# A change to a kernel

A Trainium2 kernel in raw Bass. Each change is traced through the code before it is run; then its result is given, and at the end why.

## The inputs

From the reference program:

~~~python
kernel_name = 'mk_sandwich_d2_jaxref_r4_246f1c'
~~~

The reference program's inputs, by name, type and shape:

~~~text
L0_attn_x: float32 [8, 1024, 256]
L0_attn_W_dq: float32 [256, 64]
L0_attn_W_uq: float32 [64, 256]
L0_attn_W_dkv: float32 [256, 64]
L0_attn_W_uk: float32 [64, 256]
L0_attn_W_uv: float32 [64, 256]
L0_attn_W_o: float32 [256, 256]
L0_ffn_fast_b: float32 [16, 16]
L0_ffn_w_fc: float32 [1024, 256]
L0_ffn_w_proj: float32 [256, 1024]
L0_ffn_u: float32 [1024, 16]
L0_ffn_v: float32 [16, 256]
L0_ffn_gate: float32 []
L1_attn_Wq: float32 [256, 256]
L1_attn_Wk: float32 [256, 256]
L1_attn_Wv: float32 [256, 256]
L1_attn_Wo: float32 [256, 256]
L1_attn_gamma: float32 [16]
L1_attn_beta: float32 [16]
L1_ffn_weight: float32 [256, 256]
L1_ffn_ln_gamma: float32 [256]
L1_ffn_ln_beta: float32 [256]
~~~

## The kernel

This version passes the check below. Parts that the changes do not touch are left out, as marked.

~~~python
from contextlib import ExitStack
import concourse.bass as bass
from concourse import mybir
F32 = mybir.dt.float32
BF16 = mybir.dt.bfloat16
ALU = mybir.AluOpType
ACT = mybir.ActivationFunctionType
AX = mybir.AxisListType
P = 128
EPS = 1e-5
EPS_IN = 1e-3
NEG = -3.0e38
PARTS = 3
Q_STACK = (0, 0, 1, 0, 1, 2)
K_STACK = (0, 1, 0, 2, 1, 0)
STACK = 16 * len(Q_STACK)
class Sizes:
    def __init__(self, x, w_dq, w_fc):
        self.B, self.S, self.D = x.shape
# ... lines 20 to 23 left out
        self.DC = self.D // P
        self.HC = self.HID // P
        self.TILES = self.B * self.S // P
        self.G = 4
        self.GT = self.G * P
        self.HPU = 4
        self.UPB = self.H // self.HPU
# ... lines 31 to 51 left out
class Resident:
    def __init__(self, nc, ctx, z):
# ... lines 54 to 56 left out
        self.ident = sb("ident", [P, P])
# ... lines 58 to 63 left out
        self.w_uv = sb("w_uv", [P, z.D])
# ... lines 65 to 68 left out
        self.w_qkv = sb("w_qkv", [P, z.DC, 3 * z.D])
# ... lines 70 to 77 left out
        self.bank = [self.psum[:, i, :] for i in range(8)]
        self.alone = ctx.enter_context(nc.semaphore("alone"))
        self.qk_dram = nc.dram_tensor("qk_parts", [PARTS, 2, z.B * z.D, z.S], BF16, kind="Internal").ap()
        self.v_dram = nc.dram_tensor("values", [z.UNITS, z.S, P], F32, kind="Internal").ap()
# ... lines 82 to 84 left out
def sems(nc, *names):
    return [nc.alloc_semaphore(n) for n in names]
# ... lines 87 to 89 left out
def statistics(m, dve, tiles, raw, mv, raw_done, mv_ready, n):
    for t, tile in enumerate(tiles):
        last = dve.bn_stats(raw[:, t, :], tile)
    last.then_inc(raw_done, 1)
    wait_alone(dve, raw_done, n + 1, m.alone)
    for t in range(len(tiles)):
        last = dve.bn_aggr(mv[:, t, :], raw[:, t, :])
    last.then_inc(mv_ready, 1)
def deviation(act, mv, sd, eps, mv_ready, sd_ready, n, credit=0, scale=1.0):
    act.wait_ge(mv_ready, n + 1 + credit)
    act.activation(sd[:, :], mv[:, :, 1], ACT.Sqrt, bias=eps[:, 0:1], scale=scale).then_inc(sd_ready, 1)
def inverse(dve, sd, rs, sd_ready, rs_ready, n):
    dve.wait_ge(sd_ready, n + 1)
    dve.reciprocal(rs[:, :], sd[:, :]).then_inc(rs_ready, 1)
    dve.wait_ge(rs_ready, n + 1)
def normalise(dve, out, tiles, mv, rs):
    for t, tile in enumerate(tiles):
        last = dve.tensor_scalar(out[:, t, :], tile, mv[:, t, 0:1], rs[:, t:t + 1], ALU.subtract, ALU.mult)
    return last
def turn_group(pe, z, banks, src, ident):
    for c in range(z.DC):
        for t in range(z.G):
            last = pe.transpose(banks[c][:, t * P:(t + 1) * P], src[:, t, c * P:(c + 1) * P], ident[:, :])
    return last
def staggered(eng, groups, ahead, behind, behind_first=False):
    for u in range(2):
        ahead(0, u)
    with eng.Fori(0, groups // 2 - 1) as i:
        for u in range(2):
            if behind_first:
                behind(i, u)
            ahead(i + 1, u)
            if not behind_first:
                behind(i, u)
    for u in range(2):
        behind(groups // 2 - 1, u)
def three_stages(eng, groups, order):
    rounds = groups // 2
    def round_of(i, has_last, has_now, has_next):
        for u in range(2):
            order(lambda fn: fn(i - 1, u) if has_last else None, lambda fn: fn(i, u) if has_now else None,
                  lambda fn: fn(i + 1, u) if has_next else None)
    round_of(-1, False, False, True)
    round_of(0, False, True, True)
    with eng.Fori(1, rounds - 1) as i:
        round_of(i, True, True, True)
    round_of(rounds - 1, True, True, False)
    round_of(rounds, True, False, False)
def of_group(z, x, n):
    return [x[:, bass.ds(n * z.G + t, 1), :] for t in range(z.G)]
def weights_pass(nc, z, m, a):
    with ExitStack() as ctx:
# ... lines 142 to 165 left out
        (loaded, ident_zero, ident_ready, zeros_ready, step, pe_step, drained, total_ready, total_in) = sems(
# ... lines 167 to 192 left out
        def _(pool):
            pool.memset(m.ident[:, :], 0.0).then_inc(ident_zero, 1)
# ... lines 195 to 200 left out
            pool.partition_all_reduce(total[:, :], sums[:, z.HC + z.DC:], P,
                                      bass.bass_isa.ReduceOp.add).then_inc(total_ready, 1)
# ... lines 203 to 205 left out
        def _(dve):
# ... lines 207 to 227 left out
            for name, w, dst, rows, width, at in ((T_FC, fc, fc_w, z.HC, z.D, 0),
                                                  (T_PROJ, proj, proj_w, z.DC, z.HID, z.HC)):
                view = neg[:, :].rearrange("p (r w) -> p r w", r=rows)
                for r in range(rows):
                    k = at + r
# ... lines 233 to 259 left out
            for n, (c, k) in enumerate((c, k) for c in range(z.DC) for k in range(z.HID // 512)):
# ... lines 261 to 266 left out
            for w in range(4):
                dst = m.w_qkv[:, :, w * z.D:(w + 1) * z.D] if w < 3 else m.wo1[:, :, :]
                take("qkv", lambda: dve.tensor_copy(dst, m.bank[w][:, :].rearrange("p (c n) -> p c n", c=z.DC)))
            for c in range(z.DC):
                view = m.w_qkv[:, c, 0:2 * z.D].rearrange("p (h f) -> p h f", f=z.DK)
# ... lines 272 to 276 left out
        def _(pe):
            pe.wait_ge(loaded, 16 * len(loads))
            pe.wait_ge(ident_ready, 2)
            pe.transpose(m.bank[0][0:rank, 0:rank], fast[:, :], m.ident[0:rank, 0:rank]).then_inc(pe_step, 1)
            pe.wait_ge(drained, pe_done["fast_t"])
            pe.matmul(m.bank[1][0:rank, 0:z.D], fast_t[:, :], v[:, :], start=True, stop=True).then_inc(pe_step, 1)
            for k in range(2):
                for t in range(4):
                    last = pe.transpose(m.bank[2 + k][0:rank, t * P:(t + 1) * P], u[:, 4 * k + t, :], m.ident[:, :])
# ... lines 286 to 289 left out
            for c in range(z.DC):
                for k in range(z.HID // 512):
                    for t in range(4):
                        last = pe.transpose(m.bank[4][:, t * P:(t + 1) * P],
                                            fc_w[:, 4 * k + t, c * P:(c + 1) * P], m.ident[:, :])
# ... lines 295 to 299 left out
            for g in range(z.HC // 2):
                if g >= 2:
                    pe.wait_ge(drained, done + g - 1)
                for j in range(2):
                    for c in range(z.DC):
                        col = j * z.D + c * P
                        last = pe.transpose(m.bank[6 + g % 2][:, col:col + P],
                                            proj_w[:, c, (2 * g + j) * P:(2 * g + j + 1) * P], m.ident[:, :])
                last.then_inc(pe_step, 1)
            for w in range(4):
                src = qkv[:, w, :, :] if w < 3 else wo[:, :, :]
                for c in range(z.DC):
                    for o in range(z.DC):
                        col = c * z.D + o * P
                        last = pe.transpose(m.bank[w][:, col:col + P], src[:, o, c * P:(c + 1) * P], m.ident[:, :])
                last.then_inc(pe_step, 1)
def latent_pass(nc, z, m, a):
    G, DC, GROUPS = z.G, z.DC, z.TILES // z.G
    xg = a["L0_attn_x"].rearrange("b s d -> (b s) d").rearrange("(n p) d -> p n d", p=P)
    with ExitStack() as ctx:
        def sb(name, shape, dt=F32):
            return [ctx.enter_context(nc.sbuf_tensor(f"l_{name}{u}", shape, dt)) for u in range(2)]
        raw, mv, sd, rs = sb("raw", [P, G, 6]), sb("mv", [P, G, 2]), sb("sd", [P, G]), sb("rs", [P, G])
        xn, xt, ct = sb("xn", [P, G, z.D]), sb("xt", [P, DC, z.GT]), sb("ct", [P, z.GT])
        parts, rest = sb("parts", [P, PARTS, 4, z.GT], BF16), sb("rest", [P, 4, z.GT])
        vx = sb("vx", [P, G, z.H, 32])
        x_loaded = sems(nc, "l_x_loaded0", "l_x_loaded1")
        stored = sems(nc, "l_stored0", "l_stored1")
        (raw_done, mv_ready, sd_ready, rs_ready, xn_ready, turned, xt_ready, c_ready, ct_ready, qk_ready,
         high_done, rest_done, mid_done, low_done, v_ready, vx_ready, ones_ready) = sems(
# ... lines 330 to 333 left out
        T0, CB, QK0, VB = 0, 2, 3, 7
        STORED = 16 * (PARTS * 4 + G)
        @block.sync
        def _(sp):
            for u in range(2):
                sp.sem_inc(stored[u], STORED)
            def load(i, u):
                n = 2 * i + u
                sp.wait_ge(mv_ready, n + 1)
                sp.dma_start(m.x[:, bass.ts(n, G), :], xg[:, bass.ts(n, G), :]).then_inc(x_loaded[u], 16)
            def store(i, u):
                n = 2 * i + u
                sp.wait_ge(vx_ready, 2 * n + 3)
                for t in range(G):
                    at = u * z.GT + t * P
                    sp.dma_start(m.v_dram[bass.ts(i, z.UPB), at:at + P, :].rearrange("g p k -> p g k"),
                                 vx[u][:, t, :, :].rearrange("p (g h) k -> p g (h k)", g=z.UPB)).then_inc(stored[u], 16)
                sp.wait_ge(low_done, n + 3)
                store_parts(sp, z, m, parts[u], stored[u], i, u)
            staggered(sp, GROUPS, load, store)
            for u in range(2):
                sp.wait_ge(stored[u], STORED * (GROUPS // 2 + 1))
        @block.vector
        def _(dve):
            for u in range(2):
                last = dve.memset(vx[u][:, :, :, 16:32], 1.0)
            last.then_inc(ones_ready, 1)
            dve.sem_inc(mv_ready, 2)
            dve.sem_inc(rest_done, 4)
            def norm(i, u):
                n = 2 * i + u
                dve.wait_ge(x_loaded[u], 16 * i + 16)
                tiles = of_group(z, m.x, n)
                statistics(m, dve, tiles, raw[u], mv[u], raw_done, mv_ready, n)
                inverse(dve, sd[u], rs[u], sd_ready, rs_ready, n)
                dve.wait_ge(turned, n + 1)
                normalise(dve, xn[u], tiles, mv[u], rs[u]).then_inc(xn_ready, 1)
            def split(i, u):
                n = 2 * i + u
                dve.wait_ge(low_done, n + 1)
                for j in range(4):
                    dve.wait_ge(high_done, 4 * n + j + 1)
                    dve.tensor_tensor(rest[u][:, j, :], m.bank[QK0 + j][:, :], parts[u][:, 0, j, :],
# ... lines 377 to 383 stand in the diff
            with pool.Fori(0, GROUPS // 2) as i:
                for u in range(2):
                    n = 2 * i + u
                    for j in range(4):
                        wait_alone(pool, mid_done, 4 * n + j + 1, m.alone)
                        last = pool.tensor_tensor(parts[u][:, 2, j, :], rest[u][:, j, :], parts[u][:, 1, j, :],
                                                  ALU.subtract)
                    last.then_inc(low_done, 1)
        @block.scalar
        def _(act):
            act.sem_inc(xt_ready, 1)
            act.sem_inc(ct_ready, 1)
            act.sem_inc(vx_ready, 1)
            def root(i, u):
                deviation(act, mv[u], sd[u], m.eps, mv_ready, sd_ready, 2 * i + u, credit=2)
            def take_turned(i, u):
                n = 2 * i + u
                act.wait_ge(turned, n + 3)
                act.wait_ge(c_ready, n + 1)
# ... lines 403 to 413 stand in the diff
                    act.activation(parts[u][:, 0, j, :], m.bank[QK0 + j][:, :], ACT.Copy).then_inc(high_done, 1)
                act.wait_ge(ones_ready, 1)
                for k in range(2):
                    act.wait_ge(v_ready, 2 * n + k + 5)
                    act.activation(vx[u][:, 2 * k:2 * k + 2, :, 0:16],
                                   m.bank[VB][:, :].rearrange("p (t h d) -> p t h d", t=2, d=16),
                                   ACT.Copy).then_inc(vx_ready, 1)
            for u in range(2):
                root(0, u)
# ... lines 423 to 464 stand in the diff
            eng.dma_start(m.qk_dram[part, j // 2, bass.ds(i * z.D + (j % 2) * P, P), u * z.GT:(u + 1) * z.GT],
                          parts[:, part, j, :]).then_inc(stored, 16)
def attend_pass(nc, z, m, softmax):
    tag = "a" if softmax else "b"
    RING = 3
    HPU, ST, UNITS = z.HPU, z.ST, z.UNITS
    ROUNDS = (UNITS - 2) // RING
    assert UNITS == RING * ROUNDS + 2
    ROWS = STACK + 2 if softmax else STACK
    steps = [(h, kt) for h in range(2) for kt in range(4 * (h + 1))]
    STEPS = len(steps)
    DIAG = [s for s, (h, kt) in enumerate(steps) if kt >= 4 * h]
    AHEAD = 2
    PAIRS = 2 if softmax else 3
    SLOTS = 4
    chunks = [(hd, qt, h) for hd in range(HPU) for qt in range(ST) for h in range(1 + qt // 4)]
    CH = len(chunks)
    SRING = 3
    with ExitStack() as ctx:
        def sb(name, shape, dt=F32, n=1):
            return [ctx.enter_context(nc.sbuf_tensor(f"{tag}_{name}{u}", shape, dt)) for u in range(n)]
        def sm(*names):
            return sems(nc, *[f"{tag}_{x}" for x in names])
# ... lines 488 to 492 left out
        stored = sm("stored0", "stored1")
        st_ready, p_ready, masked, pv_done, o_taken = sm("st_ready", "p_ready", "masked", "pv_done", "o_taken")
        LOADED = 16 * (2 * len(Q_STACK) + 1)
        STORED = 16 * 2 * HPU
        PV, PR, OT, STK, DR = SLOTS, PAIRS, 1, SRING, 2
        if softmax:
# ... lines 499 to 502 left out
            split, = sb("split", [P, 2, HPU * ST], BF16)
            rows, = sb("rows", [P, 2, HPU * ST], BF16)
            rows_loaded = sm(*[f"rows_loaded{r}" for r in range(RING)])
            (bias_zero, bias_ready, peak_set, s_ready, s_taken, npeak_ready, high_ready, split_ready,
             rows_ready, ones_ready) = sm("bias_zero", "bias_ready", "peak_set", "s_ready", "s_taken", "npeak_ready",
                                          "high_ready", "split_ready", "rows_ready", "ones_ready")
# ... lines 509 to 519 left out
        def all_units(eng, unit):
            with eng.Fori(0, ROUNDS) as i:
# ... lines 522 to 526 left out
        def _(sp):
            for u in range(2):
                sp.sem_inc(stored[u], STORED)
            def load(n, r):
                for tile, which, stack in ((qs[r], 0, Q_STACK), (ks[r], 1, K_STACK)):
                    for g, part in enumerate(stack):
                        src = m.qk_dram[part, which, bass.ts(n, HPU * z.DK), :]
                        sp.dma_start(tile[16 * g:16 * g + 16, :, :], src.rearrange("(h d) t -> d h t", d=z.DK)
                                     ).then_inc(loaded[r], 16)
                sp.dma_start(vs[r][:, :, :], m.v_dram[bass.ts(n, 1), :, :].rearrange("n (k p) c -> p (n k) c", p=P)
                             ).then_inc(loaded[r], 16)
            def load_rows(n, r):
                sp.wait_ge(rows_ready, n + 1)
                for k in range(2):
                    at = qs[r][STACK + k:STACK + k + 1, :, :].rearrange("o h (q b i) -> o (h q) b i", b=4, i=32)
                    for b in range(4):
                        sp.dma_start(at[:, :, b, :], rows[32 * b:32 * b + 32, k, :]).then_inc(rows_loaded[r], 16)
            def store(n, h):
                sp.wait_ge(o_taken, 2 * n + h + 1 + OT)
                for hd in range(HPU):
                    row = 32 * hd
                    sp.dma_start(m.num_dram[bass.ds(z.DK * (HPU * n + hd), z.DK), h * 512:(h + 1) * 512],
                                 osb[h][row:row + z.DK, :]).then_inc(stored[h], 16)
                    sp.dma_start(m.den_dram[bass.ds(HPU * n + hd, 1), h * 512:(h + 1) * 512],
                                 osb[h][row + z.DK:row + z.DK + 1, :]).then_inc(stored[h], 16)
# ... lines 552 to 564 left out
            for h in range(2):
                sp.wait_ge(stored[h], STORED * (UNITS + 1))
        @block.gpsimd
        def _(pool):
# ... lines 569 to 573 left out
            def unit(n, r, rnd, ahead, far):
                for d, s in enumerate(DIAG):
# ... lines 576 to 583 left out
        def _(act):
            act.sem_inc(p_ready, PR)
            act.sem_inc(o_taken, OT)
            def take_sums(n, h):
                act.wait_ge(pv_done, STEPS * n + (4, STEPS)[h] + PV)
                act.wait_ge(stored[h], STORED * n + STORED)
                act.activation(osb[h][:, :], m.bank[OB], ACT.Copy).then_inc(o_taken, 1)
            def weights(n, s):
                act.wait_ge(pv_done, STEPS * n + s + 1)
                for k in range(2):
                    act.wait_ge(st_ready, 2 * STEPS * n + 2 * s + k + 1)
                    heads = 2 if softmax or k == 0 else 1
                    at = score_bank(s, 2 * k)
                    act.activation(p[s % SLOTS][:, 2 * k:2 * k + heads, q0(s):512], m.psum[:, at:at + heads, q0(s):512],
# ... lines 598 to 611 left out
        def _(dve):
# ... lines 613 to 628 left out
            last.then_inc(ones_ready, 1)
# ... lines 630 to 645 left out
            def largest(n, before):
# ... lines 647 to 649 left out
                dve.tensor_copy(split[:, 0, :], npeak[:, :]).then_inc(high_ready, 1)
                dve.wait_ge(high_ready, n + 1)
                dve.tensor_tensor(split[:, 1, :], npeak[:, :], split[:, 0, :], ALU.subtract).then_inc(split_ready, 1)
# ... lines 653 to 668 left out
        def _(pe):
            pe.sem_inc(pv_done, PV)
            if softmax:
                pe.wait_ge(ones_ready, 1)
# ... lines 673 to 706 left out
            def unit(n, r, rnd, ahead, far):
# ... lines 708 to 718 left out
                for s in range(STEPS):
# ... lines 720 to 723 left out
                    at = (n, r, t) if t < STEPS else (n + 1, (r + 1) % RING, t - STEPS)
# ... lines 725 to 743 left out
def mix_pass(nc, z, m, wo, den_eps):
    tag = "m0" if den_eps is None else "m1"
    G, DC, GROUPS = z.G, z.DC, z.TILES // z.G
    with ExitStack() as ctx:
# ... lines 748 to 751 left out
        raw, mv, sd, rs = sb("raw", [P, G, 6]), sb("mv", [P, G, 2]), sb("sd", [P, G]), sb("rs", [P, G])
        zt = sb("zt", [P, G, z.D])
        loaded = sems(nc, f"{tag}_loaded0", f"{tag}_loaded1")
        (dens_loaded, padded, inverted, inv_stored, att_ready, y_ready, raw_done, mv_ready, sd_ready, rs_ready,
         zt_ready, added) = sems(nc, *[f"{tag}_{x}" for x in (
# ... lines 757 to 821 left out
def norm_sums(m, dve, banks, raw, mv, sd, rs, zt, y_ready, raw_done, mv_ready, sd_ready, rs_ready, added, zt_ready, n,
# ... lines 823 to 825 left out
    inverse(dve, sd, rs, sd_ready, rs_ready, n)
    if gain:
        factor, gained, ready = gain
        dve.tensor_scalar(gained[:, :], rs[:, :], factor, None, ALU.mult).then_inc(ready, 1)
        dve.wait_ge(ready, n + 1)
        rs = gained
    dve.wait_ge(added, n + 1)
    normalise(dve, zt, banks, mv, rs).then_inc(zt_ready, 1)
def add_group(pool, z, m, zt, zt_ready, added, i, u, credit):
    n = 2 * i + u
    wait_alone(pool, zt_ready, n + 1 + credit, m.alone)
    x = m.x[:, bass.ts(n, z.G), :]
    pool.tensor_tensor(x, x, zt[u][:, :, :], ALU.add).then_inc(added, 1)
def add_to_x(pool, z, m, zt, zt_ready, added, groups, credit=2):
    pool.sem_inc(added, 2)
    with pool.Fori(0, groups // 2) as i:
        for u in range(2):
            add_group(pool, z, m, zt, zt_ready, added, i, u, credit)
def mlp_pass(nc, z, m):
    G, DC, HC, GROUPS = z.G, z.DC, z.HC, z.TILES // z.G
    with ExitStack() as ctx:
        def sb(name, shape, dt=F32, n=2):
            return [ctx.enter_context(nc.sbuf_tensor(f"f_{name}{u}", shape, dt)) for u in range(n)]
        raw, mv, sd, rs = sb("raw", [P, G, 6]), sb("mv", [P, G, 2]), sb("sd", [P, G]), sb("rs", [P, G])
        raw2, mv2, sd2, rs2 = sb("raw2", [P, G, 6]), sb("mv2", [P, G, 2]), sb("sd2", [P, G]), sb("rs2", [P, G])
        xn, xt, zt = sb("xn", [P, G, z.D]), sb("xt", [P, DC, z.GT]), sb("zt", [P, G, z.D])
        relu, hid = sb("relu", [P, z.GT], n=4), sb("hid", [P, HC, z.GT])
        (raw_done, mv_ready, sd_ready, rs_ready, xn_ready, turned, xt_ready, fc_ready, relu_ready, hid_ready, y_ready,
         raw2_done, mv2_ready, sd2_ready, rs2_ready, zt_ready, added) = sems(nc, *["f_" + x for x in (
             "raw_done", "mv_ready", "sd_ready", "rs_ready", "xn_ready", "turned", "xt_ready", "fc_ready", "relu_ready",
             "hid_ready", "y_ready", "raw2_done", "mv2_ready", "sd2_ready", "rs2_ready", "zt_ready", "added")])
        block = ctx.enter_context(nc.Block())
        T0, F0, Y0 = 0, 2, 6
        banks = [m.psum[:, Y0 + t // 2, (t % 2) * z.D:(t % 2 + 1) * z.D] for t in range(G)]
        @block.vector
        def _(dve):
            dve.sem_inc(hid_ready, 4)
            dve.sem_inc(zt_ready, 1)
            def norm(i, u):
                n = 2 * i + u
                tiles = of_group(z, m.x, n)
                statistics(m, dve, tiles, raw[u], mv[u], raw_done, mv_ready, n)
                inverse(dve, sd[u], rs[u], sd_ready, rs_ready, n)
                dve.wait_ge(turned, n + 1)
                normalise(dve, xn[u], tiles, mv[u], rs[u]).then_inc(xn_ready, 1)
# ... lines 871 to 879 left out
            for u in range(2):
                norm(0, u)
            square(0, 0)
            with dve.Fori(0, GROUPS // 2 - 1) as i:
                norm(i + 1, 0)
                square(i, 1)
                out(i, 0)
                norm(i + 1, 1)
# ... lines 888 to 896 left out
        def _(act):
            act.sem_inc(xt_ready, 1)
            act.sem_inc(relu_ready, 4)
            def root(i, u):
                deviation(act, mv[u], sd[u], m.eps, mv_ready, sd_ready, 2 * i + u)
            def take_turned(i, u):
                n = 2 * i + u
                act.wait_ge(turned, n + 3)
                act.wait_ge(fc_ready, HC * n + HC)
                for c in range(DC):
                    last = act.activation(xt[u][:, c, :], m.bank[T0 + c], ACT.Copy)
                last.then_inc(xt_ready, 1)
# ... lines 909 to 916 left out
            for u in range(2):
                root(0, u)
                take_turned(0, u)
            rectify(0, 0)
            with act.Fori(0, GROUPS // 2 - 1) as i:
                root(i + 1, 0)
                rectify(i, 1)
                take_turned(i + 1, 0)
                root2(i, 0)
                root(i + 1, 1)
                rectify(i + 1, 0)
                take_turned(i + 1, 1)
# ... lines 929 to 933 left out
        def _(pe):
            pe.sem_inc(turned, 2)
            pe.sem_inc(fc_ready, 2 * HC)
            pe.sem_inc(y_ready, 2)
            def turn(i, u):
                n = 2 * i + u
                pe.wait_ge(xn_ready, n + 1)
                pe.wait_ge(xt_ready, n + 1)
                turn_group(pe, z, m.bank[T0:T0 + DC], xn[u], m.ident).then_inc(turned, 1)
            def hidden(i, u):
                n = 2 * i + u
                pe.wait_ge(xt_ready, n + 2)
                for j in range(HC):
                    pe.wait_ge(relu_ready, HC * n + j + 1)
                    for c in range(DC):
                        last = pe.matmul(m.bank[F0 + j % 4], m.w_fc[:, c, j * P:(j + 1) * P], xt[u][:, c, :],
                                         start=(c == 0), stop=(c == DC - 1))
                    last.then_inc(fc_ready, 1)
            def project(i, u):
                n = 2 * i + u
                pe.wait_ge(zt_ready, n + 1)
                pe.wait_ge(hid_ready, HC * n + HC + 4)
                for t, bank in enumerate(banks):
                    for j in range(HC):
                        last = pe.matmul(bank, hid[u][:, j, t * P:(t + 1) * P], m.w_proj[:, j, :], start=(j == 0),
                                         stop=(j == HC - 1))
                last.then_inc(y_ready, 1)
            for u in range(2):
                turn(0, u)
            hidden(0, 0)
            with pe.Fori(0, GROUPS // 2 - 1) as i:
                hidden(i, 1)
                turn(i + 1, 0)
                project(i, 0)
                hidden(i + 1, 0)
                turn(i + 1, 1)
                project(i, 1)
            hidden(GROUPS // 2 - 1, 1)
            for u in range(2):
                project(GROUPS // 2 - 1, u)
def features_pass(nc, z, m):
    G, DC, GROUPS, H2 = z.G, z.DC, z.TILES // z.G, 2 * z.H
    W = 2 * z.D
    with ExitStack() as ctx:
        def sb(name, shape, dt=F32):
            return [ctx.enter_context(nc.sbuf_tensor(f"g_{name}{u}", shape, dt)) for u in range(2)]
        raw, mv, sd, rs = sb("raw", [P, G, 6]), sb("mv", [P, G, 2]), sb("sd", [P, G]), sb("rs", [P, G])
        xn, xt = sb("xn", [P, G, z.D]), sb("xt", [P, DC, z.GT])
        qk, sq = sb("qk", [P, G, W]), sb("sq", [P, W])
        var, hsd, hrs = sb("var", [P, G, H2]), sb("hsd", [P, G, H2]), sb("hrs", [P, G, H2])
        feat = sb("feat", [P, 4, z.GT])
# ... lines 985 to 991 stand in the diff
             "raw_done", "mv_ready", "sd_ready", "rs_ready", "xn_ready", "turned", "xt_ready", "qk_ready", "qk_taken",
             "sq_ready", "var_ready", "hsd_ready", "hrs_ready", "qn_ready", "ft_ready", "feat_ready", "high_done",
# ... lines 994 to 1015 stand in the diff
            for u in range(2):
                last = dve.memset(vx[u][:, :, :, 16:32], 1.0)
# ... lines 1018 to 1036 stand in the diff
                for t in range(G):
                    view = qk[u][:, t, :].rearrange("p (h f) -> p h f", f=z.DK)
                    last = dve.tensor_tensor(view, view, hrs[u][:, t, :].unsqueeze(2).to_broadcast([P, H2, z.DK]), ALU.mult)
                last.then_inc(qn_ready, 1)
            def split(i, u):
                n = 2 * i + u
                dve.wait_ge(feat_ready, 4 * n + 6)
                dve.wait_ge(stored[u], STORED * i + STORED)
                dve.tensor_copy(parts[u][:, 0, :, :], feat[u][:, :, :]).then_inc(high_done, 1)
                dve.wait_ge(high_done, n + 1)
                dve.wait_ge(low_done, n + 1)
# ... lines 1048 to 1054 stand in the diff
            with pool.Fori(0, GROUPS // 2) as i:
                for u in range(2):
                    n = 2 * i + u
                    wait_alone(pool, mid_done, n + 1, m.alone)
                    pool.tensor_tensor(parts[u][:, 2, :, :], rest[:, :, :], parts[u][:, 1, :, :], ALU.subtract
                                       ).then_inc(low_done, 1)
        @block.scalar
        def _(act):
            act.sem_inc(xt_ready, 1)
            act.sem_inc(qk_taken, 2)
            act.sem_inc(feat_ready, 2)
            act.sem_inc(vx_ready, 1)
            def root(i, u):
                deviation(act, mv[u], sd[u], m.eps, mv_ready, sd_ready, 2 * i + u)
            def take_turned(i, u):
                n = 2 * i + u
                act.wait_ge(turned, n + 3)
                act.wait_ge(v_ready, 2 * n + 2)
                for c in range(DC):
                    last = act.activation(xt[u][:, c, :], m.bank[T0 + c], ACT.Copy)
                last.then_inc(xt_ready, 1)
            def take_heads(i, u):
                n = 2 * i + u
                act.wait_ge(ft_ready, 4 * n + 4)
                for t in range(G):
                    act.wait_ge(qk_ready, G * n + t + 1)
# ... lines 1081 to 1092 stand in the diff
            def take_features(i, u):
                n = 2 * i + u
                act.wait_ge(rest_done, n + 1)
                for j in range(4):
# ... lines 1097 to 1104 stand in the diff
            pe.sem_inc(v_ready, 4)
            pe.sem_inc(ft_ready, 8)
            def turn(i, u):
                n = 2 * i + u
                pe.wait_ge(xn_ready, n + 1)
                pe.wait_ge(xt_ready, n + 1)
                turn_group(pe, z, m.bank[T0:T0 + DC], xn[u], m.ident).then_inc(turned, 1)
            def project(i, u):
                n = 2 * i + u
                pe.wait_ge(xt_ready, n + 2)
                for t in range(G):
                    pe.wait_ge(qk_taken, G * n + t + 1)
                    for c in range(DC):
# ... lines 1118 to 1131 stand in the diff
                for j in range(4):
                    pe.wait_ge(feat_ready, 4 * n + j + 1)
                    for t in range(G):
                        last = pe.transpose(m.bank[F0 + j % 2][:, t * P:(t + 1) * P], qk[u][:, t, j * P:(j + 1) * P],
                                            m.ident[:, :])
                    last.then_inc(ft_ready, 1)
            three_stages(pe, GROUPS, lambda last, now, next: (last(turn_features), now(project), next(turn)))
def scale_pass(nc, z, m, normed):
    G, GROUPS = z.G, z.TILES // z.G
    with ExitStack() as ctx:
        def sb(name, shape, dt=F32):
            return [ctx.enter_context(nc.sbuf_tensor(f"s_{name}{u}", shape, dt)) for u in range(2)]
        raw, mv, sd, rs = sb("raw", [P, G, 6]), sb("mv", [P, G, 2]), sb("sd", [P, G]), sb("rs", [P, G])
        (raw_done, mv_ready, sd_ready, rs_ready, inner_ready, gained, normed_ready, peaked) = sems(
            nc, *["s_" + x for x in ("raw_done", "mv_ready", "sd_ready", "rs_ready", "inner_ready", "gained",
                                     "normed_ready", "peaked")])
        block = ctx.enter_context(nc.Block())
        @block.vector
        def _(dve):
            def measure(i, u):
                n = 2 * i + u
                statistics(m, dve, of_group(z, m.x, n), raw[u], mv[u], raw_done, mv_ready, n)
            def divide(i, u):
                n = 2 * i + u
                inverse(dve, sd[u], rs[u], sd_ready, rs_ready, n)
                for t, (dst, tile) in enumerate(zip(of_group(z, normed, n), of_group(z, m.x, n))):
                    last = dve.tensor_scalar(dst, tile, mv[u][:, t, 0:1], rs[u][:, t:t + 1], ALU.subtract, ALU.mult)
                last.then_inc(inner_ready, 1)
            def largest(n):
                dve.wait_ge(normed_ready, n + 1)
                dve.tensor_reduce(m.peaks[:, bass.ds(n, 1)], normed[:, bass.ts(n, G), :], AX.XY, ALU.max,
                                  apply_absolute_value=True).then_inc(peaked, 1)
            for u in range(2):
                measure(0, u)
            for u in range(2):
                divide(0, u)
                measure(1, u)
            with dve.Fori(1, GROUPS // 2 - 1) as i:
                for u in range(2):
                    divide(i, u)
                    measure(i + 1, u)
# ... lines 1173 to 1179 left out
        def _(pool):
            with pool.Fori(0, GROUPS // 2) as i:
                for u in range(2):
                    n = 2 * i + u
                    wait_alone(pool, inner_ready, n + 1, m.alone)
                    view = normed[:, bass.ts(n, G), :]
# ... lines 1186 to 1191 left out
        def _(act):
            with act.Fori(0, GROUPS // 2) as i:
                for u in range(2):
                    deviation(act, mv[u], sd[u], m.eps_both, mv_ready, sd_ready, 2 * i + u, scale=1.0 + EPS_IN)
def ternary_pass(nc, z, m, normed, out):
    G, DC, GROUPS = z.G, z.DC, z.TILES // z.G
    QB, EPS = 128.0, 1e-5
    og = out.rearrange("b s d -> (b s) d").rearrange("(n p) d -> p n d", p=P)
    with ExitStack() as ctx:
        def sb(name, shape, dt=F32):
            return [ctx.enter_context(nc.sbuf_tensor(f"t_{name}{u}", shape, dt)) for u in range(2)]
        raw, mv, sd, rs = sb("raw", [P, G, 6]), sb("mv", [P, G, 2]), sb("sd", [P, G]), sb("rs", [P, G])
        grs, xt, zt = sb("grs", [P, G]), sb("xt", [P, DC, z.GT]), sb("zt", [P, G, z.D])
# ... lines 1205 to 1207 left out
        stored = sems(nc, "t_stored0", "t_stored1")
        (peak_ready, gamma_ready, setup, capped, turned, xt_ready, y_ready, raw_done, mv_ready, sd_ready, rs_ready,
         grs_ready, zt_ready, added) = sems(nc, *["t_" + x for x in (
             "peak_ready", "gamma_ready", "setup", "capped", "turned", "xt_ready", "y_ready", "raw_done", "mv_ready",
             "sd_ready", "rs_ready", "grs_ready", "zt_ready", "added")])
        block = ctx.enter_context(nc.Block())
        T0 = 0
# ... lines 1215 to 1218 left out
        def _(sp):
            with sp.Fori(0, GROUPS // 2) as i:
                for u in range(2):
                    n = 2 * i + u
                    sp.wait_ge(added, n + 3)
                    sp.dma_start(og[:, bass.ts(n, G), :], m.x[:, bass.ts(n, G), :]).then_inc(stored[u], 16)
            for u in range(2):
                sp.wait_ge(stored[u], 16 * (GROUPS // 2))
        @block.vector
        def _(dve):
# ... lines 1229 to 1241 left out
            dve.sem_inc(xt_ready, 2)
            dve.sem_inc(zt_ready, 2)
            def cap(i, u):
                n = 2 * i + u
                dve.wait_ge(turned, n + 1)
                dve.tensor_scalar(cap_in[u][:, :, :], normed[:, bass.ts(n, G), :], factor[:, 0:1], QB - EPS, ALU.mult,
                                  ALU.min).then_inc(capped, 1)
            def floor(i, u):
                n = 2 * i + u
                dve.wait_ge(turned, n + 3)
                dve.wait_ge(y_ready, n + 1)
                for c in range(DC):
                    last = dve.tensor_scalar(xt[u][:, c, :], m.bank[T0 + 2 * u + c], EPS - QB, None, ALU.max)
                last.then_inc(xt_ready, 1)
            def norm(i, u):
                norm_sums(m, dve, banks(u), raw[u], mv[u], sd[u], rs[u], zt[u], y_ready, raw_done, mv_ready, sd_ready,
                          rs_ready, added, zt_ready, 2 * i + u, 2, gain=(gain[:, 0:1], grs[u], grs_ready))
            three_stages(dve, GROUPS, lambda last, now, next: (last(norm), next(cap), now(floor)))
        @block.gpsimd
        def _(pool):
            pool.wait_ge(peak_ready, 1)
            pool.partition_all_reduce(gamma[:, :], peak[:, :], P, bass.bass_isa.ReduceOp.max).then_inc(gamma_ready, 1)
            add_to_x(pool, z, m, zt, zt_ready, added, GROUPS)
        @block.scalar
        def _(act):
            act.wait_ge(setup, SETUP)
            with act.Fori(0, GROUPS // 2) as i:
                for u in range(2):
                    deviation(act, mv[u], sd[u], m.eps, mv_ready, sd_ready, 2 * i + u, scale=gain2[:, 0:1])
        @block.tensor
        def _(pe):
            pe.sem_inc(y_ready, 2)
            pe.sem_inc(turned, 2)
            def turn(i, u):
                n = 2 * i + u
                pe.wait_ge(capped, n + 1)
                pe.wait_ge(xt_ready, n + 1)
                for c in range(DC):
                    for t in range(G):
                        src = cap_in[u][:, t, c * P:(c + 1) * P]
                        last = pe.transpose(m.bank[T0 + 2 * u + c][:, t * P:(t + 1) * P], src, m.ident[:, :])
                last.then_inc(turned, 1)
            def project(i, u):
                n = 2 * i + u
                pe.wait_ge(xt_ready, n + 3)
                pe.wait_ge(zt_ready, n + 1)
                for t, bank in enumerate(banks(u)):
                    for c in range(DC):
                        last = pe.matmul(bank, xt[u][:, c, t * P:(t + 1) * P], m.w_ter[:, c, :], start=(c == 0),
                                         stop=(c == DC - 1))
                last.then_inc(y_ready, 1)
# ... lines 1293 to 1311 left out
~~~

## The check

Each version is built for the chip and then run in the instruction-level simulator with its race detector on. The run must end, and the outputs must be finite and agree with the reference within bounds. A version can fail by a data race, a semaphore race, a deadlock, NaN or inf, wrong values, a read of memory that it has not written, or a refusal by the build. The simulator fills memory that was never written with NaN and refuses most reads of bytes that still belong to an earlier tile. The race detector takes semaphore waits and drains, with what follows from them, as order. Queue order serves between TensorE's matmuls and transposes, except in the row-tile case below; on another engine it does not order a compute instruction's write after an earlier compute instruction's read, whatever the distance. It also counts as data races, when nothing orders them, two engines on one PSUM bank and 32-partition quadrant, reads included; two matmuls from different row tiles of one tiling mode into one bank and quadrant; and two Pool instructions in which different Q7 cores both read or both write the same 16 partitions, the cores being counted from each operand's start partition. A wait on an engine's compute instruction covers its earlier compute instructions. Most reads of SBUF or PSUM bytes last written under another tensor's name are refused, padding included.

## Change 1, to the kernel above

~~~diff
--- before.py
+++ after.py
@@ -377,7 +377,7 @@
                                       ALU.subtract).then_inc(rest_done, 1)
                     dve.wait_ge(rest_done, 4 * n + j + 5)
                     dve.tensor_copy(parts[u][:, 1, j, :], rest[u][:, j, :]).then_inc(mid_done, 1)
-            staggered(dve, GROUPS, norm, split, behind_first=True)
+            staggered(dve, GROUPS, norm, split)
         @block.gpsimd
         def _(pool):
             pool.sem_inc(low_done, 2)
@@ -403,11 +403,13 @@
                 for c in range(DC):
                     last = act.activation(xt[u][:, c, :], m.bank[T0 + c][:, :], ACT.Copy)
                 last.then_inc(xt_ready, 1)
-            def rest_of_group(i, u):
+            def take_down(i, u):
                 n = 2 * i + u
                 act.wait_ge(c_ready, n + 3)
                 act.wait_ge(v_ready, 2 * n + 2)
                 act.activation(ct[u][:, :], m.bank[CB][:, :], ACT.Copy).then_inc(ct_ready, 1)
+            def take_heads(i, u):
+                n = 2 * i + u
                 act.wait_ge(stored[u], STORED * i + STORED)
                 for j in range(4):
                     act.wait_ge(qk_ready, 4 * n + j + 1)
@@ -423,42 +425,67 @@
                 take_turned(0, u)
             with act.Fori(0, GROUPS // 2 - 1) as i:
                 for u in range(2):
-                    rest_of_group(i, u)
+                    take_down(i, u)
                     root(i + 1, u)
+                    take_heads(i, u)
                     take_turned(i + 1, u)
             for u in range(2):
-                rest_of_group(GROUPS // 2 - 1, u)
+                take_down(GROUPS // 2 - 1, u)
+                take_heads(GROUPS // 2 - 1, u)
         @block.tensor
         def _(pe):
             pe.sem_inc(turned, 2)
             pe.sem_inc(c_ready, 2)
             pe.sem_inc(v_ready, 4)
-            def turn(i, u):
-                n = 2 * i + u
-                pe.wait_ge(xn_ready, n + 1)
-                pe.wait_ge(xt_ready, n + 1)
-                turn_group(pe, z, m.bank[T0:T0 + DC], xn[u], m.ident).then_inc(turned, 1)
-            def project(i, u):
+            def turn(i, u, c):
+                n = 2 * i + u
+                if c == 0:
+                    pe.wait_ge(xn_ready, n + 1)
+                    pe.wait_ge(xt_ready, n + 1)
+                for t in range(G):
+                    last = pe.transpose(m.bank[T0 + c][:, t * P:(t + 1) * P], xn[u][:, t, c * P:(c + 1) * P],
+                                        m.ident[:, :])
+                if c == DC - 1:
+                    last.then_inc(turned, 1)
+            def down(i, u):
                 n = 2 * i + u
                 pe.wait_ge(xt_ready, n + 2)
                 pe.wait_ge(ct_ready, n + 1)
                 for c in range(DC):
                     last = pe.matmul(m.bank[CB][:, :], m.w_down[:, c, :], xt[u][:, c, :], start=(c == 0), stop=(c == DC - 1))
                 last.then_inc(c_ready, 1)
+            def heads(i, u):
+                n = 2 * i + u
                 pe.wait_ge(ct_ready, n + 2)
                 for j in range(4):
                     w = (m.w_uq, m.w_uk)[j // 2]
                     pe.wait_ge(rest_done, 4 * n + j + 1)
                     pe.matmul(m.bank[QK0 + j][:, :], w[:, (j % 2) * P:(j % 2 + 1) * P], ct[u][:, :],
                               start=True, stop=True).then_inc(qk_ready, 1)
+            def values(i, u, k):
+                n = 2 * i + u
+                pe.wait_ge(vx_ready, 2 * n + k + 1)
+                for t in range(2):
+                    cols = slice((2 * k + t) * P, (2 * k + t + 1) * P)
+                    last = pe.matmul(m.bank[VB][:, t * z.D:(t + 1) * z.D], ct[u][:, cols], m.w_uv[:, :],
+                                     start=True, stop=True)
+                last.then_inc(v_ready, 1)
+            for u in range(2):
+                for c in range(DC):
+                    turn(0, u, c)
+            with pe.Fori(0, GROUPS // 2 - 1) as i:
+                for u in range(2):
+                    down(i, u)
+                    turn(i + 1, u, 0)
+                    heads(i, u)
+                    values(i, u, 0)
+                    turn(i + 1, u, 1)
+                    values(i, u, 1)
+            for u in range(2):
+                down(GROUPS // 2 - 1, u)
+                heads(GROUPS // 2 - 1, u)
                 for k in range(2):
-                    pe.wait_ge(vx_ready, 2 * n + k + 1)
-                    for t in range(2):
-                        cols = slice((2 * k + t) * P, (2 * k + t + 1) * P)
-                        last = pe.matmul(m.bank[VB][:, t * z.D:(t + 1) * z.D], ct[u][:, cols], m.w_uv[:, :],
-                                         start=True, stop=True)
-                    last.then_inc(v_ready, 1)
-            staggered(pe, GROUPS, turn, project, behind_first=True)
+                    values(GROUPS // 2 - 1, u, k)
 def store_parts(eng, z, m, parts, stored, i, u):
     for part in range(PARTS):
         for j in range(4):
@@ -985,7 +1012,7 @@
         parts = sb("parts", [P, PARTS, 4, z.GT], BF16)
         rest = ctx.enter_context(nc.sbuf_tensor("g_rest", [P, 4, z.GT], F32))
         vx = sb("vx", [P, G, z.H, 32])
-        stored = sems(nc, "g_stored0", "g_stored1")
+        v_stored, stored = sems(nc, "g_v_stored0", "g_v_stored1"), sems(nc, "g_stored0", "g_stored1")
         (raw_done, mv_ready, sd_ready, rs_ready, xn_ready, turned, xt_ready, qk_ready, qk_taken, sq_ready, var_ready,
          hsd_ready, hrs_ready, qn_ready, ft_ready, feat_ready, high_done, rest_done, mid_done, low_done, v_ready,
          vx_ready, ones_ready) = sems(nc, *["g_" + x for x in (
@@ -994,22 +1021,24 @@
              "rest_done", "mid_done", "low_done", "v_ready", "vx_ready", "ones_ready")])
         block = ctx.enter_context(nc.Block())
         T0, Q0, VB, F0 = 0, 2, 4, 5
-        STORED = 16 * (PARTS * 4 + G)
+        V_STORED, STORED = 16 * G, 16 * PARTS * 4
         @block.sync
         def _(sp):
             for u in range(2):
+                sp.sem_inc(v_stored[u], V_STORED)
                 sp.sem_inc(stored[u], STORED)
-            with sp.Fori(0, GROUPS // 2) as i:
-                for u in range(2):
-                    n = 2 * i + u
-                    sp.wait_ge(vx_ready, 2 * n + 3)
-                    for t in range(G):
-                        at = u * z.GT + t * P
-                        sp.dma_start(m.v_dram[bass.ts(i, z.UPB), at:at + P, :].rearrange("g p k -> p g k"),
-                                     vx[u][:, t, :, :].rearrange("p (g h) k -> p g (h k)", g=z.UPB)).then_inc(stored[u], 16)
-                    sp.wait_ge(low_done, n + 2)
-                    store_parts(sp, z, m, parts[u], stored[u], i, u)
-            for u in range(2):
+            def store_values(i, u):
+                sp.wait_ge(vx_ready, 2 * (2 * i + u) + 3)
+                for t in range(G):
+                    at = u * z.GT + t * P
+                    sp.dma_start(m.v_dram[bass.ts(i, z.UPB), at:at + P, :].rearrange("g p k -> p g k"),
+                                 vx[u][:, t, :, :].rearrange("p (g h) k -> p g (h k)", g=z.UPB)).then_inc(v_stored[u], 16)
+            def store_features(i, u):
+                sp.wait_ge(low_done, 2 * i + u + 2)
+                store_parts(sp, z, m, parts[u], stored[u], i, u)
+            staggered(sp, GROUPS, store_values, store_features)
+            for u in range(2):
+                sp.wait_ge(v_stored[u], V_STORED * (GROUPS // 2 + 1))
                 sp.wait_ge(stored[u], STORED * (GROUPS // 2 + 1))
         @block.vector
         def _(dve):
@@ -1018,19 +1047,22 @@
             last.then_inc(ones_ready, 1)
             dve.sem_inc(var_ready, 2)
             dve.sem_inc(rest_done, 2)
+            def measure(i, u):
+                n = 2 * i + u
+                statistics(m, dve, of_group(z, m.x, n), raw[u], mv[u], raw_done, mv_ready, n)
             def norm(i, u):
                 n = 2 * i + u
-                tiles = of_group(z, m.x, n)
-                statistics(m, dve, tiles, raw[u], mv[u], raw_done, mv_ready, n)
                 inverse(dve, sd[u], rs[u], sd_ready, rs_ready, n)
                 dve.wait_ge(turned, n + 1)
-                normalise(dve, xn[u], tiles, mv[u], rs[u]).then_inc(xn_ready, 1)
-            def scale_heads(i, u):
+                normalise(dve, xn[u], of_group(z, m.x, n), mv[u], rs[u]).then_inc(xn_ready, 1)
+            def sum_squares(i, u):
                 n = 2 * i + u
                 for t in range(G):
                     dve.wait_ge(sq_ready, G * n + t + 1)
                     dve.tensor_reduce(var[u][:, t, :], sq[t % 2][:, :].rearrange("p (h f) -> p h f", f=z.DK), AX.X,
                                       ALU.add).then_inc(var_ready, 1)
+            def scale_heads(i, u):
+                n = 2 * i + u
                 dve.wait_ge(hsd_ready, n + 1)
                 dve.reciprocal(hrs[u][:, :, :], hsd[u][:, :, :]).then_inc(hrs_ready, 1)
                 dve.wait_ge(hrs_ready, n + 1)
@@ -1048,7 +1080,8 @@
                 dve.tensor_tensor(rest[:, :, :], feat[u][:, :, :], parts[u][:, 0, :, :], ALU.subtract).then_inc(rest_done, 1)
                 dve.wait_ge(rest_done, n + 3)
                 dve.tensor_copy(parts[u][:, 1, :, :], rest[:, :, :]).then_inc(mid_done, 1)
-            three_stages(dve, GROUPS, lambda last, now, next: (last(split), next(norm), now(scale_heads)))
+            three_stages(dve, GROUPS, lambda last, now, next: (next(measure), now(sum_squares), next(norm), last(split),
+                                                               now(scale_heads)))
         @block.gpsimd
         def _(pool):
             pool.sem_inc(low_done, 1)
@@ -1081,12 +1114,15 @@
                     act.wait_ge(var_ready, G * n + t + 1)
                     act.activation(sq[t % 2][:, :], m.bank[Q0 + t % 2], ACT.Square).then_inc(sq_ready, 1)
                     act.activation(qk[u][:, t, :], m.bank[Q0 + t % 2], ACT.Copy).then_inc(qk_taken, 1)
-                act.wait_ge(ones_ready, 1)
-                act.wait_ge(stored[u], STORED * i + STORED)
-                for k in range(2):
-                    act.wait_ge(v_ready, 2 * n + k + 5)
-                    act.activation(vx[u][:, 2 * k:2 * k + 2, :, 0:16],
-                                   m.bank[VB].rearrange("p (t h d) -> p t h d", t=2, d=16), ACT.Copy).then_inc(vx_ready, 1)
+                    if t % 2:
+                        act.wait_ge(ones_ready, 1)
+                        act.wait_ge(v_stored[u], V_STORED * i + V_STORED)
+                        act.wait_ge(v_ready, 2 * n + t // 2 + 5)
+                        act.activation(vx[u][:, t - 1:t + 1, :, 0:16],
+                                       m.bank[VB].rearrange("p (t h d) -> p t h d", t=2, d=16), ACT.Copy
+                                       ).then_inc(vx_ready, 1)
+            def root_of_heads(i, u):
+                n = 2 * i + u
                 act.wait_ge(var_ready, G * n + G + 2)
                 act.activation(hsd[u][:, :, :], var[u][:, :, :], ACT.Sqrt, bias=m.eps[:, 0:1], scale=1.0 / z.DK
                                ).then_inc(hsd_ready, 1)
@@ -1097,8 +1133,8 @@
                     act.wait_ge(ft_ready, 4 * n + j + 9)
                     act.activation(feat[u][:, j, :], m.bank[F0 + j % 2], ACT.Identity, bias=m.beta_col[:, 0:1],
                                    scale=m.gamma_col[:, 0:1]).then_inc(feat_ready, 1)
-            three_stages(act, GROUPS, lambda last, now, next: (last(take_features), next(root), now(take_heads),
-                                                               next(take_turned)))
+            three_stages(act, GROUPS, lambda last, now, next: (last(take_features), now(take_heads), next(root),
+                                                               now(root_of_heads), next(take_turned)))
         @block.tensor
         def _(pe):
             pe.sem_inc(turned, 2)
@@ -1118,14 +1154,13 @@
                         last = pe.matmul(m.bank[Q0 + t % 2], xt[u][:, c, t * P:(t + 1) * P], m.w_qkv[:, c, 0:W],
                                          start=(c == 0), stop=(c == DC - 1))
                     last.then_inc(qk_ready, 1)
-                for k in range(2):
-                    pe.wait_ge(vx_ready, 2 * n + k + 1)
-                    for t in range(2):
-                        for c in range(DC):
-                            cols = slice((2 * k + t) * P, (2 * k + t + 1) * P)
-                            last = pe.matmul(m.bank[VB][:, t * z.D:(t + 1) * z.D], xt[u][:, c, cols],
-                                             m.w_qkv[:, c, W:W + z.D], start=(c == 0), stop=(c == DC - 1))
-                    last.then_inc(v_ready, 1)
+                    if t % 2:
+                        pe.wait_ge(vx_ready, 2 * n + t // 2 + 1)
+                        for k, tile in enumerate((t - 1, t)):
+                            for c in range(DC):
+                                last = pe.matmul(m.bank[VB][:, k * z.D:(k + 1) * z.D], xt[u][:, c, tile * P:(tile + 1) * P],
+                                                 m.w_qkv[:, c, W:W + z.D], start=(c == 0), stop=(c == DC - 1))
+                        last.then_inc(v_ready, 1)
             def turn_features(i, u):
                 n = 2 * i + u
                 pe.wait_ge(qn_ready, n + 1)
~~~

### Trace

**Step 1, the hunks.**
- Latent DVE: `staggered(dve, GROUPS, norm, split)` now puts norm(n+2) before split(n). It touches raw, mv, sd, rs, xn, rest, parts.
- Latent ACT: `rest_of_group` becomes `take_down` and `take_heads`, with `root` between them. It touches ct, vx, parts, banks 2 to 7.
- Latent PE: `turn` is cut by c, `project` into `down`, `heads`, `values`. It touches banks 0,1; 2; 3 to 6; 7.
- Features semaphores: `v_stored` is new; `STORED` goes from 256 to 192 and `V_STORED` is 64.
- Features SP: one loop becomes `staggered(sp, GROUPS, store_values, store_features)`.
- Features DVE: `norm` gives up `measure`, `scale_heads` gives up `sum_squares`; new order.
- Features ACT: vx copies move into the t loop, `root_of_heads` is split off; new order.
- Features PE: value matmuls move into the t loop (bank 4).

**Step 2, latent counts.** After group n (n=2i+u): turned = n+3, c_ready = n+3, xt_ready = n+2, ct_ready = n+2, mv_ready = n+3, low_done = n+3, v_ready = 2n+6, vx_ready = 2n+3, rest_done = 4n+8. The credits stay as they were.

**Step 3, latent start.** PE runs turn(0,0), then turn(0,1), which needs xt_ready 2 from take_turned(0,0). ACT runs root(0,0), take_turned(0,0), root(0,1), and DVE runs norm(0), norm(1). SP has issued both loads because `wait_ge(mv_ready, n + 1)` asks for 1 and 2, which the credit meets. The start runs.

**Step 4, can a middle latent trip deadlock?** Orders:
- PE: down(n), turn(n+2,0), heads(n), values(n,0), turn(n+2,1), values(n,1).
- ACT: take_down(n), root(n+2), take_heads(n), take_turned(n+2).
- DVE: norm(n+2), split(n).
- SP: load(n+2), store(n).

down(n) needs xt_ready n+2 and ct_ready n+1, both from earlier slots. take_down(n) needs c_ready n+3 from down(n) and v_ready 2n+2, the values of n-2. root(n+2) needs statistics n+2, whose DVE predecessor is split(n-1). That split needs high_done of n-1, which take_heads(n-1) gives before take_down(n). load(n+2) follows store(n-1), which needs Pool n-1, hence split(n-1) again: available.

norm(n+2) then needs sd_ready n+3 and turned n+3, the turn of n done long before. turn(n+2,0) gets xn_ready n+3, and xt_ready n+3 from take_turned(n+1), in the previous slot. heads(n) needs `rest_done, 4 * n + j + 1`, which is rest j of n-1, before norm(n+2) on DVE. values(n,1) needs vx_ready 2n+2, the first copy of n. take_heads(n) needs stored of n-2, and SP reaches store(n-2) two slots earlier. Every edge points backwards.

**Step 5, latent tail.** ACT does take_down, take_heads for the last two groups; PE does down, heads, values 0 and 1; DVE does split twice; SP stores twice. heads(last) needs rest of last-1, whose split is waiting only for that group's high_done. The chain closes, and all increments total as before.

**Step 6, latent memory.** Does norm(n+2) overwrite mv[u] or rs[u] while normalise(n) may still read? `wait_alone(dve, raw_done, n + 1, m.alone)` sits before bn_aggr, and a wait on the later bn_stats covers normalise(n). The body of wait_alone is left out; its arguments show the raw_done wait. bn_stats rewriting raw[u] comes after the sd_ready wait of n, which follows mv_ready and so bn_aggr(n). sd[u] is rewritten by ACT after mv_ready n+5-2, covering reciprocal(n).

Bank 0 and bank 1 are rewritten after the xt_ready wait at c == 0, which also precedes c == 1. Bank 2: ct_ready n+1. ct[u]: v_ready 2n+2 says values(n-2,1) is done, which covers heads(n-2), as matmuls complete in program order. xt[u]: `act.wait_ge(c_ready, n + 1)` remains. Bank 7: vx_ready. No site is left open.

x_loaded[u] cannot mix increments: load(n+2) waits for statistics n, beyond the DVE wait for load n.

**Step 7, has_written.** Each half of bank 7 is a single start=True matmul in the latent pass. In features, both c matmuls of one half end before the other half starts. The Trainium skill's PSUM page says a first matmul clears the bank's bits and not its data, so the finished half keeps its values. Transposes between the pieces use banks 0 and 1, while bank 2 accumulates contiguously in `down`.

**Step 8, features, middle slot m.**
- DVE: measure(m+2), sum_squares(m), norm(m+2), split(m-2), scale_heads(m).
- ACT: take_features(m-2), take_heads(m), root(m+2), root_of_heads(m), take_turned(m+2).
- PE: turn_features(m-2), project(m), turn(m+2).

measure(m+2) needs only DVE's own raw_done. take_heads needs ft_ready 4m+4, which is turn_features(m-2), first on PE. At t=1 ACT increments qk_taken before it waits v_ready 2m+5; PE has issued those values after qk t=1 with vx_ready 2m+1 already true. At t=2 PE needs qk_taken 4m+3 (t=0 taken) and ACT needs var_ready 4m+3 (sum 0). At t=3 PE needs qk_taken 4m+4, then vx_ready 2m+2, the t=1 copy. No circle.

root(m+2) needs mv_ready m+3: measured at the slot's start. norm(m+2) needs that root, after take_heads(m), whose sums DVE has already given. root_of_heads needs var_ready 4m+6, all four sums. take_turned(m+2) needs v_ready 2m+6 = values(m,1), which also covers every qk matmul on xt[u].

**Step 9, does SP's stagger lock?** store_values(n+2) stands ahead of store_features(n). It needs vx of n+2, from ACT slot n+2. That slot waits v_stored for n, issued before store_features(n-1), which needs split(n-1), DVE slot n+1. split(n) needs stored of n-2; store_features(n-2) follows only store_values(n), in slot n. So neither asks for a later SP item. Round 0 has split absent, and SP waits only for vx of groups 0 to 2.

**Step 10, store counts.** Values: four DMAs of 16 per group are 64 = V_STORED. Features: PARTS*4 = 12 DMAs are 192 = STORED. ACT waits 64i+64 before each vx half, and store_values(i) follows vx_ready 2n+3, after both waits. DVE's `STORED * i + STORED` precedes parts writes, and store_features(i) follows low_done n+2. The pairs never mix. The final waits are (GROUPS//2+1) multiples, matching credit plus stores.

**Step 11, features memory.** mv[u], rs[u]: measure's raw_done wait covers normalise(m). var[u]: scale_heads(m-2) waited hsd_ready, so ACT had read. hsd[u]: root_of_heads waits on var_ready of m, covering reciprocal(m-2). hrs[u]: hsd_ready m follows that var_ready, covering the multiply of m-2. qk[u]: ft_ready. sq[t%2]: var_ready. rest: low_done n+1 and Pool n-1. feat[u]: rest_done n+1.

**Step 12, build.** All operands keep engines and memories; GpSimd touches no PSUM. Two semaphores are added; the total cannot be formed with lines left out. No SBUF grows.

**Step 13, weighing.** The riskiest new access is mv[u] rewritten by the earlier `measure`, closed by the raw_done wait in `statistics`. The riskiest order is SP's store_values(n+2) before store_features(n), closed by DVE's split lagging two groups. No fault was found; the forecast is a pass.

Verdict before the run: it passes the check (chance of passing: 88 in 100).

### Result

The version passed the check.

## Why change 1 passed

A near version deadlocked:

~~~text
DeadlockException: Deadlock detected!
simulate(): machine quiescent with 22 timeline(s) still parked — deadlock:
  Core 0: PL waits for DVE, DVE waits for ACT, ACT waits for SP, SP waits for PL.
  The program has branches, so an instruction said to be still to come may never run.
  Core 0: PL is stuck at I-7471 (EventSemaphore, just before kernel.py:1090): g_mid_done (Sem121) is 0 and must be >= 1. DVE I-7289 (TensorCopy, kernel.py:1080) would add 1, but comes 16 instructions after I-7253, where DVE is stuck; 5 more instructions would add to it.
[cut]
~~~

From that version to this one:

~~~diff
--- before.py
+++ after.py
@@ -1013,5 +1013,5 @@
         rest = ctx.enter_context(nc.sbuf_tensor("g_rest", [P, 4, z.GT], F32))
         vx = sb("vx", [P, G, z.H, 32])
-        stored = sems(nc, "g_stored0", "g_stored1")
+        v_stored, stored = sems(nc, "g_v_stored0", "g_v_stored1"), sems(nc, "g_stored0", "g_stored1")
         (raw_done, mv_ready, sd_ready, rs_ready, xn_ready, turned, xt_ready, qk_ready, qk_taken, sq_ready, var_ready,
          hsd_ready, hrs_ready, qn_ready, ft_ready, feat_ready, high_done, rest_done, mid_done, low_done, v_ready,
@@ -1022,20 +1022,22 @@
         block = ctx.enter_context(nc.Block())
         T0, Q0, VB, F0 = 0, 2, 4, 5
-        STORED = 16 * (PARTS * 4 + G)
+        V_STORED, STORED = 16 * G, 16 * PARTS * 4
         @block.sync
         def _(sp):
             for u in range(2):
+                sp.sem_inc(v_stored[u], V_STORED)
                 sp.sem_inc(stored[u], STORED)
-            with sp.Fori(0, GROUPS // 2) as i:
-                for u in range(2):
-                    n = 2 * i + u
-                    sp.wait_ge(vx_ready, 2 * n + 3)
-                    for t in range(G):
-                        at = u * z.GT + t * P
-                        sp.dma_start(m.v_dram[bass.ts(i, z.UPB), at:at + P, :].rearrange("g p k -> p g k"),
-                                     vx[u][:, t, :, :].rearrange("p (g h) k -> p g (h k)", g=z.UPB)).then_inc(stored[u], 16)
-                    sp.wait_ge(low_done, n + 2)
-                    store_parts(sp, z, m, parts[u], stored[u], i, u)
-            for u in range(2):
+            def store_values(i, u):
+                sp.wait_ge(vx_ready, 2 * (2 * i + u) + 3)
+                for t in range(G):
+                    at = u * z.GT + t * P
+                    sp.dma_start(m.v_dram[bass.ts(i, z.UPB), at:at + P, :].rearrange("g p k -> p g k"),
+                                 vx[u][:, t, :, :].rearrange("p (g h) k -> p g (h k)", g=z.UPB)).then_inc(v_stored[u], 16)
+            def store_features(i, u):
+                sp.wait_ge(low_done, 2 * i + u + 2)
+                store_parts(sp, z, m, parts[u], stored[u], i, u)
+            staggered(sp, GROUPS, store_values, store_features)
+            for u in range(2):
+                sp.wait_ge(v_stored[u], V_STORED * (GROUPS // 2 + 1))
                 sp.wait_ge(stored[u], STORED * (GROUPS // 2 + 1))
         @block.vector
@@ -1115,5 +1117,5 @@
                     if t % 2:
                         act.wait_ge(ones_ready, 1)
-                        act.wait_ge(stored[u], STORED * i + STORED)
+                        act.wait_ge(v_stored[u], V_STORED * i + V_STORED)
                         act.wait_ge(v_ready, 2 * n + t // 2 + 5)
                         act.activation(vx[u][:, t - 1:t + 1, :, 0:16],
~~~

The sharpest risk is the vx copy moved into ACT's t loop. At t=1 of group m, ACT holds back the squares for t=2 and t=3. DVE cannot pass `sum_squares(m)` without them, and its new order places `split(m-2)` behind that call. The wait at t=1 must therefore not depend on `split(m-2)`.

`act.wait_ge(v_stored[u], V_STORED * i + V_STORED)` meets this. Beyond the credit it counts value DMAs alone, through group m-2 (64 a group). SP issues those once vx is ready and its earlier queue has drained, and the last feature store ahead of them is that of group m-5.

The near version waited on the shared `stored[u]`, 256 per group including twelve feature DMAs. At group 2, i=1, that is 512: the credit of 256 plus all of group 0. Those feature stores need `low_done`, which Pool gives after `mid_done`, which `split(0)` gives. The message shows this ring: PL waits for DVE, DVE for ACT, ACT for SP, SP for PL, with `g_mid_done` 0 where 1 is needed. The ACT and DVE waits are likely `stored[0]` and `sq_ready`, since the visible message names neither.

The kernel before the change escaped because `last(split)` came first on DVE and ACT's stored wait came after all four squares. Whether `v_stored` alone suffices without SP's `staggered` was not run. The deciding rule comes from the code: in-order queues and their wait counts.

On a chip. No chip run of this version is shown, and a pass in the simulator leaves that open.

The trace in hindsight. The forecast was right. Step 9 decided it, with step 10's split into 64 and 192: ACT waits for value stores only.

Two steps contain false words. Step 5: "split is waiting only for that group's high_done"; it also waits `low_done, n + 1`, which with credit 2 means Pool through n-2, and its own `rest_done`. Step 9: "follows only store_values(n)"; SP's queue also puts store_features(n-3) earlier, needing split(n-3) from slot n-1. Both waits still point backwards.

Step 13 ranked the SP stagger as the riskiest order; the near version's code points to the semaphore that ACT waits on instead, though no run separates it from the stagger. Step 6 rested on the left-out body of `wait_alone`, and step 12 on an unformed semaphore total. The pass settles both for the checker.

To carry over. When a wait moves inside a producer loop and the consumer's queue is reordered, list every increment the awaited count includes. Check that none comes from work queued behind that loop's consumer.
